# Compressed interaction network over 39 embedding fields with a top MLP

A Trainium2 kernel in raw Bass, and a series of changes to it. Each change is traced through the code, then its result is given.

GpSimd gathers the embeddings of 128 examples per group, the tensor engine transposes them, the scalar engine stages them, and the sync engine stores them to `xt` and loads them back in chunks of 32 examples. For each chunk the vector engine writes products into the six-slot ring `prod`, and the tensor engine multiplies them by the weights of three layers into `z[0]`, `z[1]` and `z[2]`. In four slots of each of layers 1 and 2 the scalar engine rounds products into high parts and the vector engine forms the low parts, so that the matmuls of seven tiles per layer run on float32r pieces. The scalar engine hands each layer's activated output to the next layer or to `direct01` and `direct2`, which the vector engine sums over the embedding dimension into `logit01` and `logit2`. Counting semaphores (`prod_ready`, `slot_free`, `hi_ready`, `lo_ready`, `direct01_ready`, `summed01` and others) order the engines, and a three-layer MLP runs at the end.

## The inputs

The reference program's inputs, by name, type and shape:

~~~text
dense_ctx: float32 [2048, 16]
ids: int32 [2048, 39]
tbl_0: float32 [12500, 16]
tbl_1: float32 [1250, 16]
tbl_2: float32 [125000, 16]
tbl_3: float32 [1000, 16]
tbl_4: float32 [125000, 16]
tbl_5: float32 [12500, 16]
tbl_6: float32 [12500, 16]
tbl_7: float32 [1250, 16]
tbl_8: float32 [1250, 16]
tbl_9: float32 [1000, 16]
tbl_10: float32 [1000, 16]
tbl_11: float32 [1000, 16]
tbl_12: float32 [1000, 16]
tbl_13: float32 [1250, 16]
tbl_14: float32 [1250, 16]
tbl_15: float32 [1000, 16]
tbl_16: float32 [125000, 16]
tbl_17: float32 [12500, 16]
tbl_18: float32 [1250, 16]
tbl_19: float32 [1250, 16]
tbl_20: float32 [12500, 16]
tbl_21: float32 [125000, 16]
tbl_22: float32 [125000, 16]
tbl_23: float32 [1000, 16]
tbl_24: float32 [1250, 16]
tbl_25: float32 [1000, 16]
tbl_26: float32 [1000, 16]
tbl_27: float32 [1000, 16]
tbl_28: float32 [1000, 16]
tbl_29: float32 [12500, 16]
tbl_30: float32 [12500, 16]
tbl_31: float32 [1000, 16]
tbl_32: float32 [1000, 16]
tbl_33: float32 [12500, 16]
tbl_34: float32 [125000, 16]
tbl_35: float32 [125000, 16]
tbl_36: float32 [1250, 16]
tbl_37: float32 [1000, 16]
tbl_38: float32 [125000, 16]
W_top1: float32 [272, 512]
b_top1: float32 [512]
W_top2: float32 [512, 256]
b_top2: float32 [256]
W_top3: float32 [256, 1]
L0_rec_w0: float32 [39, 39, 128]
L0_rec_w1: float32 [39, 64, 128]
L0_rec_w2: float32 [39, 64, 128]
L0_rec_b0: float32 [128]
L0_rec_b1: float32 [128]
L0_rec_b2: float32 [128]
~~~

## The kernel

This version passes the check below.

~~~python
import concourse.bass as bass
from concourse import mybir
from contextlib import ExitStack
F32 = mybir.dt.float32
I32 = mybir.dt.int32
F32R = mybir.dt.float32r
ALU = mybir.AluOpType
ACT = mybir.ActivationFunctionType
AXIS = mybir.AxisListType
B, F, D, P = 2048, 39, 16, 128
S = 128
HALF = S // 2
GROUPS = B // P
CHUNKS = 4
CB = P // CHUNKS
N = CB * D
DIAG = 3
T0 = 7
R0 = DIAG * F
R0_LAST = 2 * F
TX = 20
WRAP = 20
RING = 6
SL0, SLX = (T0 + 1) // 2, TX // 2
SLC = SL0 + 2 * SLX
COLS = B * D
HALF_SLOT = 2
SPLIT_SLOTS = (1, 4, 7)
SPLIT_RING = 2
assert all(b - a >= RING for a, b in zip(SPLIT_SLOTS, SPLIT_SLOTS[SPLIT_RING:]))
SLOT_TILES = [(2 * k, 2 * k + 1) for k in range(SLX - 1)]
SLOT_TILES.insert(HALF_SLOT, (TX - 2, TX - 1))
SPLIT_TILES = [t for k in SPLIT_SLOTS for t in SLOT_TILES[k]]
PLAIN_TILES = [t for t in range(TX - 1) if t not in SPLIT_TILES]
SPLITS = len(SPLIT_TILES) + 1
ROUNDED_SLOTS = sorted((HALF_SLOT,) + SPLIT_SLOTS)
ROUNDED = len(ROUNDED_SLOTS)
EARLY = sum(k < RING for k in ROUNDED_SLOTS)
SUB_LAG = 2
X0_DIAG_DMAS, X0_PAIRS_DMAS, ST_DMAS = 2 * DIAG, 3, 4
RAW_DMAS, WEIGHT_DMAS, TOP_DMAS = 4, 8, 6
H1, H2, DENSE = 512, 256, 16
NB = 512
def top_order():
    steps = []
    for n in range(B // NB + 1):
        if n < B // NB:
            steps += [("h1", n, m) for m in range(H1 // P)]
        if n > 0:
            steps += [("h2", n - 1, m) for m in range(H2 // P)] + [("y", n - 1, 0)]
    return steps
TOP_ORDER = top_order()
TOP_STEPS = len(TOP_ORDER)
def last_h1(n):
    return TOP_ORDER.index(("h1", n, H1 // P - 1)) + 1
def build(nc, tables, ids, dense_t, w0f, w0s, w1, w2, b0, b1, b2, wt1, bt1, wt2, bt2, wt3, out):
    xt = nc.dram_tensor("x0_transposed", [F + WRAP, COLS], F32, kind="Internal").ap()
    ctx = ExitStack()
    with ctx:
        def sb(name, shape, dt=F32):
            return ctx.enter_context(nc.sbuf_tensor(name, shape, dt))
        def ps(name):
            return ctx.enter_context(nc.psum_tensor(name, [P, N], F32))
        def sem(name):
            return ctx.enter_context(nc.semaphore(name))
        x0_pairs = [sb(f"x0_pairs{i}", [P, TX, N]) for i in range(2)]
        x0_diag = sb("x0_diag", [P, T0 + 1, N])
        prod = sb("prod", [P, RING, 2, N])
        prod_hi = sb("prod_hi", [P, SPLIT_RING, 2, N], F32R)
        prod_lo = sb("prod_lo", [P, SPLIT_RING, 2, N], F32R)
        half_parts = sb("half_parts", [P, N], F32R)
        xk1 = sb("xk1", [P, N])
        xk2 = sb("xk2", [P, N])
        direct01 = [sb(f"direct01_{i}", [P, N]) for i in range(2)]
        direct2 = sb("direct2", [P, N])
        logit01 = sb("logit01", [P, CB + B])
        logit2 = sb("logit2", [P, CB + B])
        idx = sb("idx", [P, F], I32)
        emb = sb("emb", [P, F * D])
        stage = sb("stage", [P, CHUNKS, D // 2, CB])
        ident = sb("ident", [P, P])
        w0_sb = sb("w0_sb", [P, T0, S])
        w_plain = [sb(f"w{n}_plain", [P, len(PLAIN_TILES), S]) for n in (1, 2)]
        w_hi = [sb(f"w{n}_hi", [P, SPLITS, S], F32R) for n in (1, 2)]
        w_lo = [sb(f"w{n}_lo", [P, SPLITS, S], F32R) for n in (1, 2)]
        wt3_sb = sb("wt3_sb", [P, H2 // P])
        b0_sb = sb("b0_sb", [P, 1])
        b1_sb = sb("b1_sb", [P, 1])
        b2_sb = sb("b2_sb", [P, 1])
        bt1_sb = sb("bt1_sb", [P, H1 // P])
        bt2_sb = sb("bt2_sb", [P, H2 // P])
        w0_swapped = x0_pairs[1][0:R0, 0:2, :].rearrange("p a n -> p (a n)")[:, 0:T0 * S]
        w_raw = [x0_pairs[1][:, 2 + 2 * i:4 + 2 * i, :].rearrange("p a n -> p (a n)")[:, 0:SPLITS * S]
                 for i in range(2)]
        def top_part(first, n):
            return x0_pairs[0][:, first:first + n, :].rearrange("p a n -> p (a n)")
        wt1a_sb, wt1b_sb, wt1c_sb = top_part(0, 1), top_part(1, 1), top_part(2, 1)[0:DENSE]
        wt2_sb = top_part(3, 2).rearrange("p (t n) -> p t n", n=H2)
        dense_sb = top_part(5, 4)[0:DENSE]
        h2_sb = top_part(9, 4).rearrange("p (i m n) -> p i m n", i=2, n=NB)
        y_sb = top_part(13, 4)[0:1]
        h1_sb = x0_diag[:].rearrange("p (i m) n -> p i m n", i=2)
        z = [ps("z0"), ps("z1"), ps("z2")]
        turned = [ps("turned0"), ps("turned1")]
        top = z + [ps("top0"), ps("top1"), ps("top2")]
        swapped_in = sem("swapped_in")
        raw_in = sem("raw_in")
        w0_summed = sem("w0_summed")
        w_hi_ready = sem("w_hi_ready")
        w_split = sem("w_split")
        weights_in = sem("weights_in")
        top_weights_in = sem("top_weights_in")
        ident_zero = sem("ident_zero")
        ident_ready = sem("ident_ready")
        idx_in = sem("idx_in")
        gather_started = sem("gather_started")
        gathered = sem("gathered")
        turned_ready = sem("turned_ready")
        stage_ready = sem("stage_ready")
        xt_stored = sem("xt_stored")
        x0_diag_in = sem("x0_diag_in")
        x0_pairs_in = [sem(f"x0_pairs_in{i}") for i in range(2)]
        prod_ready = sem("prod_ready")
        hi_ready = sem("hi_ready")
        lo_ready = sem("lo_ready")
        slot_free = sem("slot_free")
        xk_ready = [sem("xk1_ready"), sem("xk2_ready")]
        direct01_ready = sem("direct01_ready")
        direct2_ready = sem("direct2_ready")
        direct01_cleared = sem("direct01_cleared")
        summed01 = sem("summed01")
        summed2 = sem("summed2")
        h_ready = sem("h_ready")
        h_relu = sem("h_relu")
        y_stored = sem("y_stored")
        print("left", nc.sbuf_bytes_remaining)
        block = ctx.enter_context(nc.Block())
        @block.sync
        def _(sp):
            sp.dma_start(w0_swapped, w0s).then_inc(swapped_in, 16)
            sp.dma_start(w0_sb[0:R0].rearrange("p t s -> p (t s)"), w0f).then_inc(swapped_in, 16)
            plain = len(PLAIN_TILES)
            for n, w in enumerate((w1, w2)):
                raw = w_raw[n].rearrange("p (t s) -> p t s", s=S)
                sp.dma_start(raw[:, 0:SPLITS - 1], w[:, plain:plain + SPLITS - 1]).then_inc(raw_in, 16)
                sp.dma_start(raw[:, SPLITS - 1], w[:, TX - 1]).then_inc(raw_in, 16)
            loads = [(w_plain[0][:], w1[:, 0:plain]), (w_plain[1][:], w2[:, 0:plain]),
                     (b0_sb[:], b0), (b1_sb[:], b1), (b2_sb[:], b2),
                     (bt1_sb[:], bt1), (bt2_sb[:], bt2), (wt3_sb[:], wt3)]
            assert len(loads) == WEIGHT_DMAS
            for dst, src in loads:
                sp.dma_start(dst, src).then_inc(weights_in, 16)
            slots_done = sp.alloc_register("slots_done")
            def ahead(value):
                return value if isinstance(value, int) else sp.snap(value)
            def store_group(bt):
                first = ahead(bt * (P * D))
                sp.wait_ge(stage_ready, 2 * (bt + 1))
                cols = xt[:, bass.ds(first, P * D)].rearrange(
                    "f (c e n) -> f c e n", c=CHUNKS, e=2)
                for half in range(2):
                    src = stage[half:2 * F:2].rearrange("p c d b -> p c (d b)")
                    sp.dma_start(cols[0:F, :, half, :], src).then_inc(xt_stored, 16)
                    sp.dma_start(cols[F:F + WRAP, :, half, :], src[0:WRAP]).then_inc(xt_stored, 16)
            def load_chunk(bt, c):
                first = ahead(bt * (P * D) + c * N)
                slots = (bt * CHUNKS + c) * SLC - SLC + SL0 + 1
                if not isinstance(bt, int):
                    sp.reg_mov(slots_done, slots)
                    slots = slots_done
                if c == 0:
                    sp.wait_ge(xt_stored, 16 * ST_DMAS * (bt + 1))
                if not (isinstance(bt, int) and bt == c == 0):
                    sp.wait_ge(prod_ready, slots)
                chunk = xt[:, bass.ds(first, N)]
                for i in range(DIAG):
                    rows = slice(i * F, (i + 1) * F)
                    shifted = bass.AP(tensor=chunk.tensor, offset=chunk[i:i + F].offset,
                                      ap=[[COLS, F], [DIAG * COLS, T0], [1, N]])
                    sp.dma_start(x0_diag[rows, 0:T0, :], shifted).then_inc(x0_diag_in, 16)
                    sp.dma_start(x0_diag[rows, T0, :], chunk[0:F]).then_inc(x0_diag_in, 16)
                buf, loaded = x0_pairs[c % 2], x0_pairs_in[c % 2]
                for half in range(2):
                    src = chunk[half:half + F - 1].rearrange("(t two) n -> t two n", two=2)[:, 0, :]
                    sp.dma_start(buf[half * HALF:(half + 1) * HALF, 0:TX - 1, :],
                                 src.partition_broadcast(HALF)).then_inc(loaded, 16)
                src = chunk[F - 1:F].rearrange("o n -> (o n)")
                sp.dma_start(buf[:, TX - 1, :], src.partition_broadcast(P)).then_inc(loaded, 16)
            def load_top():
                sp.wait_ge(prod_ready, (GROUPS * CHUNKS - 1) * SLC + SL0 + 1)
                loads = [
                    (wt1a_sb[0:HALF], wt1[HALF:P]), (wt1a_sb[HALF:P], wt1[0:HALF]),
                    (wt1b_sb, wt1[P:2 * P]), (wt1c_sb, wt1[2 * P:2 * P + DENSE]),
                    (wt2_sb, wt2.rearrange("(t p) n -> p t n", p=P)), (dense_sb, dense_t),
                ]
                assert len(loads) == TOP_DMAS
                for dst, src in loads:
                    sp.dma_start(dst, src).then_inc(top_weights_in, 16)
            store_group(0)
            sp.wait_ge(w0_summed, 1)
            sp.wait_ge(w_split, 2)
            load_chunk(0, 0)
            def group(bt, last):
                for c in range(CHUNKS):
                    if c == 2 and not last:
                        store_group(bt + 1)
                    if c < CHUNKS - 1:
                        load_chunk(bt, c + 1)
                    elif not last:
                        load_chunk(bt + 1, 0)
                    else:
                        load_top()
            with sp.Fori(0, GROUPS - 1) as bt:
                group(bt, False)
            group(GROUPS - 1, True)
            sp.wait_ge(h_relu, TOP_STEPS)
            sp.dma_start(out, y_sb).then_inc(y_stored, 16)
            sp.wait_ge(y_stored, 16)
        @block.gpsimd
        def _(pool):
            nc.gpsimd.memset(ident[:], 0.0).then_inc(ident_zero, 1)
            pool.wait_ge(ident_zero, 1)
            nc.gpsimd.affine_select(out=ident[:], in_=ident[:], compare_op=ALU.not_equal, fill=1.0,
                                    base=0, pattern=[[-1, P]], channel_multiplier=1
                                    ).then_inc(ident_ready, 1)
            def gather(bt, first):
                if not first:
                    pool.wait_ge(gathered, 16 * F * bt)
                    pool.sem_inc(gather_started, 1)
                pool.dma_start(idx[:], ids[bass.ds(bt * P, P), :]).then_inc(idx_in, 16)
                pool.wait_ge(idx_in, 16 * (bt + 1))
                if not first:
                    pool.wait_ge(turned_ready, 2 * bt)
                pool.sem_inc(gather_started, 1)
                for f in range(F):
                    nc.gpsimd.indirect_dma_start(
                        out=emb[:, f * D:(f + 1) * D], out_offset=None, in_=tables[f],
                        in_offset=bass.IndirectOffsetOnAxis(ap=idx[:, f:f + 1], axis=0),
                    ).then_inc(gathered, 16)
            gather(0, True)
            with pool.Fori(1, GROUPS) as bt:
                gather(bt, False)
        @block.vector
        def _(dve):
            nc.vector.memset(direct01[1][:], 0.0).then_inc(direct01_cleared, 1)
            nc.vector.memset(z[2][:], 0.0).then_inc(summed2, 1)
            dve.sem_inc(slot_free, RING)
            dve.wait_ge(swapped_in, 32)
            w0 = w0_sb[0:R0].rearrange("p t s -> p (t s)")
            nc.vector.tensor_tensor(w0, w0, w0_swapped, ALU.add).then_inc(w0_summed, 1)
            for n in range(2):
                dve.wait_ge(w_hi_ready, n + 1)
                nc.vector.tensor_tensor(w_lo[n][:].rearrange("p t s -> p (t s)"), w_raw[n],
                                        w_hi[n][:].bitcast(F32).rearrange("p t s -> p (t s)"),
                                        ALU.subtract).then_inc(w_split, 1)
            def product(slot, pos, a, xk):
                rows, n = a.shape[0], a.shape[1]
                dve.wait_ge(slot_free, slot + 1)
                nc.vector.tensor_tensor(prod[0:rows, pos % RING, 0:n, :], a,
                                        xk.unsqueeze(1).broadcast_to([rows, n, N]),
                                        ALU.mult).then_inc(prod_ready, 1)
            def layer0(slot, pos, chunk):
                dve.wait_ge(x0_diag_in, 16 * X0_DIAG_DMAS * (chunk + 1))
                for k in range(SL0):
                    n = min(2, T0 - 2 * k)
                    product(slot + k, pos + k, x0_diag[0:R0, 2 * k:2 * k + n, :],
                            x0_diag[0:R0, T0, :])
            def low_parts(k, pos, split, layer, chunk):
                dve.wait_ge(hi_ready, (chunk * 2 + layer - 1) * ROUNDED + ROUNDED_SLOTS.index(k) + 1)
                held = prod[:, pos % RING]
                if k == HALF_SLOT:
                    nc.vector.tensor_tensor(half_parts[HALF:P], held[HALF:P, 1, :],
                                            half_parts[HALF:P].bitcast(F32),
                                            ALU.subtract).then_inc(lo_ready, 1)
                else:
                    nc.vector.tensor_tensor(prod_lo[:, split % SPLIT_RING], held,
                                            prod_hi[:, split % SPLIT_RING].bitcast(F32),
                                            ALU.subtract).then_inc(lo_ready, 1)
            def layer(n, slot, pos, split, copies, xk, chunk):
                for k in range(SLX + SUB_LAG):
                    if k < SLX:
                        t = SLOT_TILES[k][0]
                        product(slot + k, pos + k, copies[:, t:t + 2, :], xk[:])
                    if k - SUB_LAG in ROUNDED_SLOTS:
                        low_parts(k - SUB_LAG, pos + k - SUB_LAG, split, n, chunk)
                        split += k - SUB_LAG in SPLIT_SLOTS
                return split
            def sum01(chunk, c):
                nc.vector.tensor_reduce(logit01[:, bass.ds(chunk * CB, CB)],
                                        direct01[(c - 1) % 2][:].rearrange("p (d b) -> p b d", b=CB),
                                        AXIS.X, ALU.add).then_inc(summed01, 1)
            def sum2(chunk):
                dve.wait_ge(direct2_ready, chunk + 1)
                nc.vector.tensor_reduce(logit2[:, bass.ds(chunk * CB, CB)],
                                        direct2[:].rearrange("p (d b) -> p b d", b=CB),
                                        AXIS.X, ALU.add).then_inc(summed2, 1)
            dve.wait_ge(direct01_cleared, 1)
            layer0(0, 0, 0)
            def group(bt, last):
                split = 0
                for c in range(CHUNKS):
                    chunk = bt * CHUNKS + c
                    slot, pos = SL0 + chunk * SLC, SL0 + c * SLC
                    copies = x0_pairs[c % 2]
                    dve.wait_ge(x0_pairs_in[c % 2],
                                16 * X0_PAIRS_DMAS * (bt * (CHUNKS // 2) + c // 2 + 1))
                    dve.wait_ge(xk_ready[0], chunk + 1)
                    split = layer(1, slot, pos, split, copies, xk1, chunk)
                    slot, pos = slot + SLX, pos + SLX
                    if not (last and c == CHUNKS - 1):
                        layer0(slot, pos, chunk + 1)
                        slot, pos = slot + SL0, pos + SL0
                    sum2(chunk)
                    dve.wait_ge(direct01_ready, 2 * chunk + 1)
                    sum01(chunk, c)
                    dve.wait_ge(xk_ready[1], chunk + 1)
                    split = layer(2, slot, pos, split, copies, xk2, chunk)
            with dve.Fori(0, GROUPS - 1) as bt:
                group(bt, False)
            group(GROUPS - 1, True)
            dve.wait_ge(direct01_ready, 2 * GROUPS * CHUNKS)
            sum01(GROUPS * CHUNKS, 0)
            sum2(GROUPS * CHUNKS)
        @block.scalar
        def _(act):
            def fill_stage(bt):
                if not (isinstance(bt, int) and bt == 0):
                    act.wait_ge(xt_stored, 16 * ST_DMAS * bt)
                for q in range(2):
                    act.wait_ge(turned_ready, 2 * bt + q + 1)
                    nc.scalar.copy(stage[0:2 * F, :, 4 * q:4 * q + 4, :].rearrange("p c d b -> p d c b"),
                                   turned[q][0:2 * F].rearrange("p (d c b) -> p d c b", d=4, c=CHUNKS)
                                   ).then_inc(stage_ready, 1)
            def round_slots(slots, slot, pos, split):
                for k in slots:
                    act.wait_ge(prod_ready, slot + k + 1)
                    held = prod[:, (pos + k) % RING]
                    if k == HALF_SLOT:
                        nc.scalar.copy(half_parts[:], held[:, 1, :]).then_inc(hi_ready, 1)
                    else:
                        nc.scalar.copy(prod_hi[:, split % SPLIT_RING], held).then_inc(hi_ready, 1)
                        split += 1
                return split
            def hand_on(layer, xk, b, slots):
                act.wait_ge(slot_free, RING + slots)
                nc.scalar.activation(xk[0:HALF], z[layer][0:HALF], ACT.Relu, bias=b[0:HALF])
                nc.scalar.activation(xk[HALF:P], z[layer][0:HALF], ACT.Relu, bias=b[0:HALF]
                                     ).then_inc(xk_ready[layer], 1)
            def direct_0(c):
                nc.scalar.activation(direct01[c % 2][HALF:P], z[0][HALF:P], ACT.Relu, bias=b0_sb[HALF:P]
                                     ).then_inc(direct01_ready, 1)
            def direct_2(chunk, slots):
                act.wait_ge(slot_free, RING + slots)
                act.wait_ge(summed2, chunk + 1)
                nc.scalar.activation(direct2[:], z[2][:], ACT.Relu, bias=b2_sb[:]
                                     ).then_inc(direct2_ready, 1)
            act.wait_ge(raw_in, 16 * RAW_DMAS)
            for n in range(2):
                nc.scalar.copy(w_hi[n][:].rearrange("p t s -> p (t s)"), w_raw[n]
                               ).then_inc(w_hi_ready, 1)
            act.wait_ge(weights_in, 16 * WEIGHT_DMAS)
            fill_stage(0)
            hand_on(0, xk1, b0_sb, SL0)
            direct_0(0)
            def group(bt, last):
                split = 0
                for c in range(CHUNKS):
                    chunk = bt * CHUNKS + c
                    slot, pos = SL0 + chunk * SLC, SL0 + c * SLC
                    split = round_slots(ROUNDED_SLOTS[:EARLY], slot, pos, split)
                    direct_2(chunk, slot)
                    split = round_slots(ROUNDED_SLOTS[EARLY:], slot, pos, split)
                    slot, pos = slot + SLX, pos + SLX
                    hand_on(1, xk2, b1_sb, slot)
                    nc.scalar.activation(direct01[c % 2][0:HALF], z[1][HALF:P], ACT.Relu, bias=b1_sb[HALF:P]
                                         ).then_inc(direct01_ready, 1)
                    if c == 1 and not last:
                        fill_stage(bt + 1)
                    if last and c == CHUNKS - 1:
                        split = round_slots(ROUNDED_SLOTS, slot, pos, split)
                    else:
                        slot, pos = slot + SL0, pos + SL0
                        split = round_slots(ROUNDED_SLOTS[:EARLY], slot, pos, split)
                        hand_on(0, xk1, b0_sb, slot)
                        act.wait_ge(summed01, chunk + 1)
                        direct_0(c + 1)
                        split = round_slots(ROUNDED_SLOTS[EARLY:], slot, pos, split)
            with act.Fori(0, GROUPS - 1) as bt:
                group(bt, False)
            group(GROUPS - 1, True)
            direct_2(GROUPS * CHUNKS, SLC * CHUNKS * GROUPS)
            for step, (kind, n, m) in enumerate(TOP_ORDER):
                act.wait_ge(h_ready, step + 1)
                acc = top[step % len(top)]
                if kind == "h1":
                    nc.scalar.activation(h1_sb[:, n % 2, m, :], acc[:], ACT.Relu,
                                         bias=bt1_sb[:, m:m + 1]).then_inc(h_relu, 1)
                elif kind == "h2":
                    nc.scalar.activation(h2_sb[:, n % 2, m, :], acc[:], ACT.Relu,
                                         bias=bt2_sb[:, m:m + 1]).then_inc(h_relu, 1)
                else:
                    nc.scalar.copy(y_sb[:, n * NB:(n + 1) * NB], acc[0:1, :]).then_inc(h_relu, 1)
        @block.tensor
        def _(pe):
            def transpose_group(bt):
                pe.wait_ge(gathered, 16 * F * (bt + 1))
                if not (isinstance(bt, int) and bt == 0):
                    pe.wait_ge(stage_ready, 2 * bt)
                for d in range(D // 2):
                    ins = nc.tensor.transpose(turned[d // 4][0:2 * F, d % 4 * P:(d % 4 + 1) * P],
                                              emb[:, d:F * D:D // 2], ident[:])
                    if d % 4 == 3:
                        ins.then_inc(turned_ready, 1)
            def layer0(slot, pos):
                for k in range(SL0):
                    pe.wait_ge(prod_ready, slot + k + 1)
                    for t in range(2 * k, min(2 * k + 2, T0)):
                        rows = R0_LAST if t == T0 - 1 else R0
                        ins = nc.tensor.matmul(z[0][:], w0_sb[0:rows, t, :],
                                               prod[0:rows, (pos + k) % RING, t % 2, :],
                                               start=(t == 0), stop=(t == T0 - 1))
                    ins.then_inc(slot_free, 1)
            def layer(n, slot, pos, split, chunk):
                whole, hi, lo = w_plain[n - 1], w_hi[n - 1], w_lo[n - 1]
                for k in range(SLX):
                    held = prod[:, (pos + k) % RING]
                    if k in ROUNDED_SLOTS:
                        pe.wait_ge(lo_ready, (chunk * 2 + n - 1) * ROUNDED + ROUNDED_SLOTS.index(k) + 1)
                    else:
                        pe.wait_ge(prod_ready, slot + k + 1)
                    terms = []
                    for place, t in enumerate(SLOT_TILES[k]):
                        if t == TX - 1:
                            i = SPLITS - 1
                            terms += [(lo[:, i, :], half_parts[:]), (hi[:, i, :], half_parts[:])]
                        elif t in SPLIT_TILES:
                            i = SPLIT_TILES.index(t)
                            p_hi = prod_hi[:, split % SPLIT_RING, place, :]
                            p_lo = prod_lo[:, split % SPLIT_RING, place, :]
                            terms += [(lo[:, i, :], p_hi), (hi[:, i, :], p_lo), (hi[:, i, :], p_hi)]
                        else:
                            terms.append((whole[:, PLAIN_TILES.index(t), :], held[:, place, :]))
                    for i, (w, x) in enumerate(terms):
                        ins = nc.tensor.matmul(z[n][:], w, x, start=(k == i == 0),
                                               stop=(k == SLX - 1 and i == len(terms) - 1))
                    ins.then_inc(slot_free, 1)
                    split += k in SPLIT_SLOTS
                return split
            pe.wait_ge(ident_ready, 1)
            transpose_group(0)
            pe.wait_ge(w0_summed, 1)
            pe.wait_ge(w_split, 2)
            pe.wait_ge(weights_in, 16 * WEIGHT_DMAS)
            layer0(0, 0)
            def group(bt, last):
                split = 0
                for c in range(CHUNKS):
                    chunk = bt * CHUNKS + c
                    slot, pos = SL0 + chunk * SLC, SL0 + c * SLC
                    pe.wait_ge(direct01_ready, 2 * chunk + 1)
                    split = layer(1, slot, pos, split, chunk)
                    slot, pos = slot + SLX, pos + SLX
                    if c == 1 and not last:
                        transpose_group(bt + 1)
                    if not (last and c == CHUNKS - 1):
                        layer0(slot, pos)
                        slot, pos = slot + SL0, pos + SL0
                    pe.wait_ge(direct2_ready, chunk + 1)
                    split = layer(2, slot, pos, split, chunk)
            with pe.Fori(0, GROUPS - 1) as bt:
                group(bt, False)
            group(GROUPS - 1, True)
            pe.wait_ge(top_weights_in, 16 * TOP_DMAS)
            pe.wait_ge(summed01, GROUPS * CHUNKS + 1)
            pe.wait_ge(summed2, GROUPS * CHUNKS + 2)
            pe.wait_ge(direct2_ready, GROUPS * CHUNKS + 1)
            for step, (kind, n, m) in enumerate(TOP_ORDER):
                acc = top[step % len(top)]
                if step >= len(top):
                    pe.wait_ge(h_relu, step - len(top) + 1)
                cols, rows = slice(n * NB, (n + 1) * NB), slice(m * P, (m + 1) * P)
                if kind == "h1":
                    terms = [(wt1a_sb[:, rows], logit01[:, CB + n * NB:CB + (n + 1) * NB]),
                             (wt1b_sb[:, rows], logit2[:, CB + n * NB:CB + (n + 1) * NB]),
                             (wt1c_sb[:, rows], dense_sb[:, cols])]
                elif kind == "h2":
                    pe.wait_ge(h_relu, last_h1(n))
                    terms = [(wt2_sb[:, k, rows], h1_sb[:, n % 2, k, :]) for k in range(H1 // P)]
                else:
                    pe.wait_ge(h_relu, step)
                    terms = [(wt3_sb[:, k:k + 1], h2_sb[:, n % 2, k, :]) for k in range(H2 // P)]
                for k, (w, x) in enumerate(terms):
                    ins = nc.tensor.matmul(acc[0:w.shape[1]], w, x, start=(k == 0),
                                           stop=(k == len(terms) - 1))
                ins.then_inc(h_ready, 1)
def kernel(**inputs):
    import numpy as np
    import concourse.bacc as bacc
    from concourse.bass_utils import run_bass_kernel_spmd
    raw = {k: np.asarray(v) for k, v in inputs.items()}
    h = np.arange(F)
    w0 = raw["L0_rec_w0"]
    w0f = np.zeros((R0, T0, S), w0.dtype)
    w0s = np.zeros((R0, T0, S), w0.dtype)
    for j in range(F // 2 + 1):
        t, rows = j // DIAG, slice(j % DIAG * F, (j % DIAG + 1) * F)
        w0f[rows, t] = w0[h, (h + j) % F]
        if j > 0:
            w0s[rows, t] = w0[(h + j) % F, h]
    def by_tile(w):
        rows = w.reshape(F * HALF, S)
        tiles = [rows[t * P:(t + 1) * P] for t in PLAIN_TILES + SPLIT_TILES]
        tiles.append(np.concatenate([rows[(TX - 1) * P:]] * 2))
        return np.ascontiguousarray(np.stack(tiles, axis=1))
    arrays = {f"in_tbl_{f}": raw[f"tbl_{f}"] for f in range(F)}
    arrays.update(
        in_ids=raw["ids"],
        in_dense_t=np.ascontiguousarray(raw["dense_ctx"].T),
        in_w0f=w0f.reshape(R0, T0 * S),
        in_w0s=w0s.reshape(R0, T0 * S),
        in_w1=by_tile(raw["L0_rec_w1"]),
        in_w2=by_tile(raw["L0_rec_w2"]),
        in_b0=raw["L0_rec_b0"].reshape(S, 1),
        in_b1=raw["L0_rec_b1"].reshape(S, 1),
        in_b2=raw["L0_rec_b2"].reshape(S, 1),
        in_wt1=raw["W_top1"],
        in_bt1=np.ascontiguousarray(raw["b_top1"].reshape(H1 // P, P).T),
        in_wt2=raw["W_top2"],
        in_bt2=np.ascontiguousarray(raw["b_top2"].reshape(H2 // P, P).T),
        in_wt3=np.ascontiguousarray(raw["W_top3"].reshape(H2 // P, P).T),
    )
    nc = bacc.Bacc("TRN2", target_bir_lowering=False, num_devices=1)
    aps = {k: nc.dram_tensor(k, a.shape, mybir.dt.from_np(a.dtype), kind="ExternalInput").ap()
           for k, a in arrays.items()}
    out = nc.dram_tensor("out_y", (1, B), F32, kind="ExternalOutput").ap()
    names = ["ids", "dense_t", "w0f", "w0s", "w1", "w2", "b0", "b1", "b2",
             "wt1", "bt1", "wt2", "bt2", "wt3"]
    build(nc, [aps[f"in_tbl_{f}"] for f in range(F)], *(aps["in_" + k] for k in names), out)
    r = run_bass_kernel_spmd(nc, [arrays], core_ids=[0])
    return r.results[0]["out_y"].reshape(B, 1)
~~~

## The check

Each version is built for the chip and then run in the instruction-level simulator with its race detector on. The run must end, and the outputs must be finite and agree with the reference within bounds. A version can fail by a data race (a PSUM bank conflict among them), a semaphore race, a deadlock, NaN or inf, wrong values, a read of memory that it has not written, or a refusal by the build. The simulator fills memory that was never written with NaN and refuses most reads of bytes that still belong to an earlier tile.

## Change 1, to the kernel above

~~~diff
--- before.py
+++ after.py
@@ -294,7 +294,6 @@
                 nc.vector.tensor_reduce(logit2[:, bass.ds(chunk * CB, CB)],
                                         direct2[:].rearrange("p (d b) -> p b d", b=CB),
                                         AXIS.X, ALU.add).then_inc(summed2, 1)
-            dve.wait_ge(direct01_cleared, 1)
             layer0(0, 0, 0)
             def group(bt, last):
                 split = 0
@@ -311,14 +310,12 @@
                         layer0(slot, pos, chunk + 1)
                         slot, pos = slot + SL0, pos + SL0
                     sum2(chunk)
-                    dve.wait_ge(direct01_ready, 2 * chunk + 1)
                     sum01(chunk, c)
                     dve.wait_ge(xk_ready[1], chunk + 1)
                     split = layer(2, slot, pos, split, copies, xk2, chunk)
             with dve.Fori(0, GROUPS - 1) as bt:
                 group(bt, False)
             group(GROUPS - 1, True)
-            dve.wait_ge(direct01_ready, 2 * GROUPS * CHUNKS)
             sum01(GROUPS * CHUNKS, 0)
             sum2(GROUPS * CHUNKS)
         @block.scalar
~~~

The change removes three waits from the vector engine: the one on `direct01_cleared` and the two on `direct01_ready` that precede calls of `sum01`. Two things are to be checked: whether the remaining waits order every scalar-engine write of `direct01` before the `sum01` that reads it, the last call included, and whether the memset of `direct01[1]` completes before the first `sum01` reads it.

`sum01` for `chunk` reads `direct01[(c - 1) % 2]`, whose two writes bring `direct01_ready` to 2*chunk. `pe.wait_ge(direct01_ready, 2 * chunk + 1)` still precedes the tensor engine's layer 1. The vector engine's product at k = 6 of that layer waits for `slot_free` at slot + 7, which is the initial 6 plus slot + 1 finished slots, so a matmul issued after that wait has completed. `sum01` stands behind that product.

For the last call, chunk 63's write of `direct01[c % 2][0:HALF]` is followed on the scalar engine by four `round_slots` copies, and `low_parts` waits for their `hi_ready` before `sum01(GROUPS * CHUNKS, 0)`. The Trainium skill's PSUM page calls this queue strict FIFO, and `hand_on` rests on the same order by signalling only its second activation.

The memset is the vector engine's first instruction. Its reader is on the same engine, behind the `slot_free` wait of the product at k = 6, and the matmuls counted there were issued after `pe.wait_ge(w0_summed, 1)`, which a vector-engine instruction behind the memset raises.

Verdict: it passes the check.

Result: the version passed the check.

## Change 2, to the kernel above

~~~diff
--- before.py
+++ after.py
@@ -24,8 +24,8 @@
 SL0, SLX = (T0 + 1) // 2, TX // 2
 SLC = SL0 + 2 * SLX
 COLS = B * D
-HALF_SLOT = 2
-SPLIT_SLOTS = (1, 4, 7)
+HALF_SLOT = 6
+SPLIT_SLOTS = (2,5,8)
 SPLIT_RING = 2
 assert all(b - a >= RING for a, b in zip(SPLIT_SLOTS, SPLIT_SLOTS[SPLIT_RING:]))
 SLOT_TILES = [(2 * k, 2 * k + 1) for k in range(SLX - 1)]
@@ -471,7 +471,7 @@
                 group(bt, False)
             group(GROUPS - 1, True)
             pe.wait_ge(top_weights_in, 16 * TOP_DMAS)
-            pe.wait_ge(summed01, GROUPS * CHUNKS + 1)
+            pe.wait_ge(summed01, GROUPS * CHUNKS)
             pe.wait_ge(summed2, GROUPS * CHUNKS + 2)
             pe.wait_ge(direct2_ready, GROUPS * CHUNKS + 1)
             for step, (kind, n, m) in enumerate(TOP_ORDER):
@@ -480,7 +480,7 @@
                     pe.wait_ge(h_relu, step - len(top) + 1)
                 cols, rows = slice(n * NB, (n + 1) * NB), slice(m * P, (m + 1) * P)
                 if kind == "h1":
-                    terms = [(wt1a_sb[:, rows], logit01[:, CB + n * NB:CB + (n + 1) * NB]),
+                    terms = [(wt1a_sb[:, rows], logit01[:, cols]),
                              (wt1b_sb[:, rows], logit2[:, CB + n * NB:CB + (n + 1) * NB]),
                              (wt1c_sb[:, rows], dense_sb[:, cols])]
                 elif kind == "h2":
~~~

The change moves `HALF_SLOT` to 6 and `SPLIT_SLOTS` to 2, 5 and 8, lowers the final `summed01` wait by one, and drops the `CB` offset when `logit01` is read. Two things are to be checked: whether each `prod_hi` and `prod_lo` buffer is free before its next write, and whether the `logit01` columns and `summed01` count used by the tensor engine match what `sum01` writes.

`ROUNDED_SLOTS` becomes 2, 5, 6, 8. A `prod_hi` or `prod_lo` buffer returns after two split slots: 2 to 8 is 6 slots, and 5 or 8 to the next layer's 2 or 5 is 7, or 11 across a `layer0`. A product at slot s waits for `slot_free` at s + 1, which is 6 plus s - 5 finished slots, so the tensor engine is past slot s - 6 before either buffer is rewritten. This place holds.

`sum01(chunk, c)` reads `direct01[(c - 1) % 2]`, the data of chunk - 1, and writes columns chunk*32 to chunk*32 + 31. The calls for chunks 0 to 63 fill columns 0 to 2047, so a count of 64 covers every column that is read.

The contents do not match. Columns 0 to 31 hold sums of the zeroed `direct01[1]`, and column b holds example b - 32. `logit01[:, cols]` therefore joins example b - 32 to `logit2` and `dense_sb` of example b in each `h1` step, while chunk 63's sums in columns 2048 to 2079 are never used. The outputs are wrong.

Verdict: it gives wrong values.

Result: the version gave wrong values.

~~~text
output 0 (2048, 1): relative error 1.448e-01 (under 2e-2 is asked for); farthest at (1739, 0): 24.968576431274414 for 13.450370788574219
~~~

## Change 3, on top of change 1

~~~diff
--- before.py
+++ after.py
@@ -71,9 +71,9 @@
         half_parts = sb("half_parts", [P, N], F32R)
         xk1 = sb("xk1", [P, N])
         xk2 = sb("xk2", [P, N])
-        direct01 = [sb(f"direct01_{i}", [P, N]) for i in range(2)]
+        direct01 = sb("direct01", [P, N])
         direct2 = sb("direct2", [P, N])
-        logit01 = sb("logit01", [P, CB + B])
+        logit01 = sb("logit01", [P, B])
         logit2 = sb("logit2", [P, CB + B])
         idx = sb("idx", [P, F], I32)
         emb = sb("emb", [P, F * D])
@@ -127,13 +127,11 @@
         xk_ready = [sem("xk1_ready"), sem("xk2_ready")]
         direct01_ready = sem("direct01_ready")
         direct2_ready = sem("direct2_ready")
-        direct01_cleared = sem("direct01_cleared")
         summed01 = sem("summed01")
         summed2 = sem("summed2")
         h_ready = sem("h_ready")
         h_relu = sem("h_relu")
         y_stored = sem("y_stored")
-        print("left", nc.sbuf_bytes_remaining)
         block = ctx.enter_context(nc.Block())
         @block.sync
         def _(sp):
@@ -242,7 +240,6 @@
                 gather(bt, False)
         @block.vector
         def _(dve):
-            nc.vector.memset(direct01[1][:], 0.0).then_inc(direct01_cleared, 1)
             nc.vector.memset(z[2][:], 0.0).then_inc(summed2, 1)
             dve.sem_inc(slot_free, RING)
             dve.wait_ge(swapped_in, 32)
@@ -276,7 +273,7 @@
                     nc.vector.tensor_tensor(prod_lo[:, split % SPLIT_RING], held,
                                             prod_hi[:, split % SPLIT_RING].bitcast(F32),
                                             ALU.subtract).then_inc(lo_ready, 1)
-            def layer(n, slot, pos, split, copies, xk, chunk):
+            def layer(n, slot, pos, split, copies, xk, chunk, sums_at, sums):
                 for k in range(SLX + SUB_LAG):
                     if k < SLX:
                         t = SLOT_TILES[k][0]
@@ -284,10 +281,13 @@
                     if k - SUB_LAG in ROUNDED_SLOTS:
                         low_parts(k - SUB_LAG, pos + k - SUB_LAG, split, n, chunk)
                         split += k - SUB_LAG in SPLIT_SLOTS
+                    if k == sums_at:
+                        sums()
                 return split
-            def sum01(chunk, c):
+            def sum01(chunk):
+                dve.wait_ge(direct01_ready, 2 * chunk + 2)
                 nc.vector.tensor_reduce(logit01[:, bass.ds(chunk * CB, CB)],
-                                        direct01[(c - 1) % 2][:].rearrange("p (d b) -> p b d", b=CB),
+                                        direct01[:].rearrange("p (d b) -> p b d", b=CB),
                                         AXIS.X, ALU.add).then_inc(summed01, 1)
             def sum2(chunk):
                 dve.wait_ge(direct2_ready, chunk + 1)
@@ -304,19 +304,16 @@
                     dve.wait_ge(x0_pairs_in[c % 2],
                                 16 * X0_PAIRS_DMAS * (bt * (CHUNKS // 2) + c // 2 + 1))
                     dve.wait_ge(xk_ready[0], chunk + 1)
-                    split = layer(1, slot, pos, split, copies, xk1, chunk)
+                    split = layer(1, slot, pos, split, copies, xk1, chunk, 8, lambda: sum2(chunk))
                     slot, pos = slot + SLX, pos + SLX
                     if not (last and c == CHUNKS - 1):
                         layer0(slot, pos, chunk + 1)
                         slot, pos = slot + SL0, pos + SL0
-                    sum2(chunk)
-                    sum01(chunk, c)
                     dve.wait_ge(xk_ready[1], chunk + 1)
-                    split = layer(2, slot, pos, split, copies, xk2, chunk)
+                    split = layer(2, slot, pos, split, copies, xk2, chunk, 3, lambda: sum01(chunk))
             with dve.Fori(0, GROUPS - 1) as bt:
                 group(bt, False)
             group(GROUPS - 1, True)
-            sum01(GROUPS * CHUNKS, 0)
             sum2(GROUPS * CHUNKS)
         @block.scalar
         def _(act):
@@ -343,8 +340,8 @@
                 nc.scalar.activation(xk[0:HALF], z[layer][0:HALF], ACT.Relu, bias=b[0:HALF])
                 nc.scalar.activation(xk[HALF:P], z[layer][0:HALF], ACT.Relu, bias=b[0:HALF]
                                      ).then_inc(xk_ready[layer], 1)
-            def direct_0(c):
-                nc.scalar.activation(direct01[c % 2][HALF:P], z[0][HALF:P], ACT.Relu, bias=b0_sb[HALF:P]
+            def direct_0():
+                nc.scalar.activation(direct01[HALF:P], z[0][HALF:P], ACT.Relu, bias=b0_sb[HALF:P]
                                      ).then_inc(direct01_ready, 1)
             def direct_2(chunk, slots):
                 act.wait_ge(slot_free, RING + slots)
@@ -358,7 +355,7 @@
             act.wait_ge(weights_in, 16 * WEIGHT_DMAS)
             fill_stage(0)
             hand_on(0, xk1, b0_sb, SL0)
-            direct_0(0)
+            direct_0()
             def group(bt, last):
                 split = 0
                 for c in range(CHUNKS):
@@ -369,7 +366,7 @@
                     split = round_slots(ROUNDED_SLOTS[EARLY:], slot, pos, split)
                     slot, pos = slot + SLX, pos + SLX
                     hand_on(1, xk2, b1_sb, slot)
-                    nc.scalar.activation(direct01[c % 2][0:HALF], z[1][HALF:P], ACT.Relu, bias=b1_sb[HALF:P]
+                    nc.scalar.activation(direct01[0:HALF], z[1][HALF:P], ACT.Relu, bias=b1_sb[HALF:P]
                                          ).then_inc(direct01_ready, 1)
                     if c == 1 and not last:
                         fill_stage(bt + 1)
@@ -380,7 +377,7 @@
                         split = round_slots(ROUNDED_SLOTS[:EARLY], slot, pos, split)
                         hand_on(0, xk1, b0_sb, slot)
                         act.wait_ge(summed01, chunk + 1)
-                        direct_0(c + 1)
+                        direct_0()
                         split = round_slots(ROUNDED_SLOTS[EARLY:], slot, pos, split)
             with act.Fori(0, GROUPS - 1) as bt:
                 group(bt, False)
@@ -468,7 +465,7 @@
                 group(bt, False)
             group(GROUPS - 1, True)
             pe.wait_ge(top_weights_in, 16 * TOP_DMAS)
-            pe.wait_ge(summed01, GROUPS * CHUNKS + 1)
+            pe.wait_ge(summed01, GROUPS * CHUNKS)
             pe.wait_ge(summed2, GROUPS * CHUNKS + 2)
             pe.wait_ge(direct2_ready, GROUPS * CHUNKS + 1)
             for step, (kind, n, m) in enumerate(TOP_ORDER):
@@ -477,7 +474,7 @@
                     pe.wait_ge(h_relu, step - len(top) + 1)
                 cols, rows = slice(n * NB, (n + 1) * NB), slice(m * P, (m + 1) * P)
                 if kind == "h1":
-                    terms = [(wt1a_sb[:, rows], logit01[:, CB + n * NB:CB + (n + 1) * NB]),
+                    terms = [(wt1a_sb[:, rows], logit01[:, cols]),
                              (wt1b_sb[:, rows], logit2[:, CB + n * NB:CB + (n + 1) * NB]),
                              (wt1c_sb[:, rows], dense_sb[:, cols])]
                 elif kind == "h2":
~~~

The change uses one `direct01` buffer, drops the `CB` offset in `logit01`, and calls `sum2` and `sum01` from inside `layer`. Two things are to be checked: whether `sum01` reads both halves of `direct01` for its own chunk before the scalar engine overwrites either, and whether the waits inside `sum2` and `sum01` can be met at their new places without a cycle among the engines.

`direct_0` for a chunk raises `direct01_ready` to 2*chunk + 1 and the write of `direct01[0:HALF]` raises it to 2*chunk + 2, the value `sum01` awaits. The next write of either half is the following `direct_0`, behind `act.wait_ge(summed01, chunk + 1)`, and the next `[0:HALF]` write comes after it in the scalar queue. Each call thus reads its own chunk, fills columns chunk*32 to chunk*32 + 31, and the 64 calls end at column 2047.

`sum2` runs at k = 8 of layer 1. `direct_2` comes after rounding slots 1, 2 and 4, whose products are done. It needs `slot_free` at RING + slot, already exceeded by the product at k = 8, and `summed2` at chunk + 1, given by the memset and the earlier `sum2` calls.

`sum01` runs at k = 3 of layer 2, after `xk_ready[1]`. The `[0:HALF]` activation directly follows that `hand_on` with no wait between, so it needs nothing later from the vector engine. The scalar wait on `summed01` stands behind the copies of slots 1, 2 and 4; only slot 1's copy, for the low part made at k = 3, is needed before `sum01`.

Verdict: it passes the check.

Result: the version passed the check.

## Change 4, on top of change 1

~~~diff
--- before.py
+++ after.py
@@ -24,8 +24,8 @@
 SL0, SLX = (T0 + 1) // 2, TX // 2
 SLC = SL0 + 2 * SLX
 COLS = B * D
-HALF_SLOT = 2
-SPLIT_SLOTS = (1, 4, 7)
+HALF_SLOT = 6
+SPLIT_SLOTS = (2,5,8)
 SPLIT_RING = 2
 assert all(b - a >= RING for a, b in zip(SPLIT_SLOTS, SPLIT_SLOTS[SPLIT_RING:]))
 SLOT_TILES = [(2 * k, 2 * k + 1) for k in range(SLX - 1)]
~~~

The change moves `HALF_SLOT` from 2 to 6 and `SPLIT_SLOTS` from 1, 4, 7 to 2, 5, 8. Two things are to be checked: whether the tensor engine has finished with `half_parts` and each `prod_hi` and `prod_lo` buffer before its next write, and whether the order of `round_slots`, `direct_2` and `hand_on` under the new `EARLY` leaves no cycle of waits.

The rounded slots are 2, 5, 6 and 8. A split buffer returns after 6 slots (2 to 8), or after 7 or 11 into the next layer; `half_parts` returns after 10 or 14. The scalar engine writes these for slot s after `prod_ready`, and the product at s waited for `slot_free` at s + 1, so 6 plus s - 5 finished slots include slot s - 6. The tensor engine's reads are over, and the low part, written after the same product, has the same cover.

`EARLY` is 2. Slot 5's product waits for `slot_free` at slot + 6, exactly the RING + slot that `direct_2` awaits, so rounding 2 and 5 demands no matmul of the current layer. `direct_2` also needs `sum2` of the previous chunk, which is behind the vector engine.

Slots 6 and 8 come next. Product 6 needs tensor slot 0 and product 8 needs slot 2, whose low part is made at k = 4. `low_parts` for 6 and 8 run at k = 8 and k = 10, so all ten slots finish and `hand_on` is released. In layer 2, `hand_on(0, ...)` after the early copies has the same threshold, and `sum01` has already run.

Verdict: it passes the check.

Result: the version passed the check.

## Change 5, on top of change 4

~~~diff
--- before.py
+++ after.py
@@ -294,6 +294,7 @@
                 nc.vector.tensor_reduce(logit2[:, bass.ds(chunk * CB, CB)],
                                         direct2[:].rearrange("p (d b) -> p b d", b=CB),
                                         AXIS.X, ALU.add).then_inc(summed2, 1)
+            dve.wait_ge(direct01_cleared, 1)
             layer0(0, 0, 0)
             def group(bt, last):
                 split = 0
@@ -310,12 +311,14 @@
                         layer0(slot, pos, chunk + 1)
                         slot, pos = slot + SL0, pos + SL0
                     sum2(chunk)
+                    dve.wait_ge(direct01_ready, 2 * chunk + 1)
                     sum01(chunk, c)
                     dve.wait_ge(xk_ready[1], chunk + 1)
                     split = layer(2, slot, pos, split, copies, xk2, chunk)
             with dve.Fori(0, GROUPS - 1) as bt:
                 group(bt, False)
             group(GROUPS - 1, True)
+            dve.wait_ge(direct01_ready, 2 * GROUPS * CHUNKS)
             sum01(GROUPS * CHUNKS, 0)
             sum2(GROUPS * CHUNKS)
         @block.scalar
~~~

The change puts back three vector-engine waits: one on `direct01_cleared` before the first `layer0`, and two on `direct01_ready` before calls of `sum01`. Two things are to be checked: whether `direct01_ready` can reach each awaited count without the scalar engine needing a later vector-engine step, and whether the increments of `direct01_ready` over all chunks add up to the final `2 * GROUPS * CHUNKS`.

Before `sum01(chunk, c)` the vector engine asks for `direct01_ready` at 2*chunk + 1. That increment is `direct_0` for this chunk: the one before the loop for chunk 0, otherwise the one in the scalar engine's previous chunk. It needs layer 0 of the chunk, finished before layer 1 began, and `summed01` at chunk, given by `sum01` of the previous chunk. Both are behind the vector engine, and the tensor engine's layer 1 already asked for the same count.

`direct01_cleared` is raised by the memset of `direct01[1]`, the vector engine's first instruction, so the wait for 1 before `layer0(0, 0, 0)` depends on no other engine.

`direct_0` runs once ahead of the loop and in every chunk but the last: 1 + 63 = 64 increments. The write of `direct01[c % 2][0:HALF]` runs in each of 64 chunks. The sum is 128, and `2 * GROUPS * CHUNKS` is 2 * 16 * 4 = 128. The 128th follows chunk 63's `hand_on(1, ...)` without a wait of its own, and that `hand_on` has already released the vector engine's last layer 2.

Verdict: it passes the check.

Result: the version passed the check.
